# A change to a kernel

A Trainium2 kernel in raw Bass. Each change is traced through the code before it is run; then its result is given, and at the end why.

## The inputs

From the reference program:

~~~python
kernel_name = 'mk_adaln_d1_jaxref_r8_b32f40'
~~~

The reference program's inputs, by name, type and shape:

~~~text
L0_attn_u: float32 [4, 512, 128]
L0_attn_w_in: float32 [384, 128]
L0_attn_b_in: float32 [384]
L0_attn_conv_w: float32 [384, 3]
L0_attn_conv_b: float32 [384]
L0_attn_w1: float32 [64, 33]
L0_attn_b1: float32 [64]
L0_attn_w2: float32 [256, 64]
L0_attn_b2: float32 [256]
L0_attn_filt_bias: float32 [2, 128]
L0_attn_filt_decay: float32 [2, 128]
L0_attn_w_out: float32 [128, 128]
L0_attn_b_out: float32 [128]
L0_ffn_gate_weight: float32 [32, 128]
L0_ffn_e_score_correction_bias: float32 [32]
L0_ffn_experts_gate_up: float32 [32, 128, 128]
L0_ffn_experts_down: float32 [32, 128, 64]
L0_ffn_shared_gate_w: float32 [128, 128]
L0_ffn_shared_up_w: float32 [128, 128]
L0_ffn_shared_down_w: float32 [128, 128]
L0_c: float32 [4, 128]
L0_wmod: float32 [128, 768]
~~~

## The kernel

This version passes the check below. Parts that the changes do not touch are left out, as marked.

~~~python
from contextlib import ExitStack
import concourse.bass as bass
import numpy as np
from concourse import mybir
F32 = mybir.dt.float32
F32R = mybir.dt.float32r
U32 = mybir.dt.uint32
I32 = mybir.dt.int32
ALU = mybir.AluOpType
ACT = mybir.ActivationFunctionType
AX_X = mybir.AxisListType.X
P = 128
B, L, D = 4, 512, 128
NJ = L // P
NT = B * NJ
NK = NJ // 2
LH = L // 2
HB = B // 2
HW = HB * D
STEPS = 4
SLOTS = 3
ORDER = 2
GROUPS = ORDER + 1
EMB, HID = 33, 64
E, TOP_K, N_GROUP, TOPK_GROUP = 32, 6, 8, 4
GS = E // N_GROUP
ROUTED_SCALE = 2.5
INTER = 64
PAIRS = E // 2
NU = PAIRS + 1
EPS = 1e-5
MAX8 = 8
BIG = 3.0e38
FREQ = 10.0
ROUND = 1.5 * 2.0 ** 23
ROOT_BITS = float(0x5F3759DF)
TWO_PI = (6.28125, 1.9340515136718750e-03, 1.2556659146298881e-06)
PI = 3.1415925
LAG = 2
SCALE_AT = ((0, 0), (0, 3))
NORMED_AT = ((0, 2), (0, 5))
TURNED_AT = ((0, 3), (0, 7))
SCALED_AT = ((0, 4), (0, 8))
LOGITS_AT = ((0, 5), (0, 9))
LOGITS_COPIED_AT = ((0, 6), (0, 10))
ROUTE_AT = ((0, 6), (1, 1), (1, 8))
WEIGHTS_TURNED_AT = ((0, 11), (1, 6), (1, 12))
WEIGHTS_COPIED_AT = ((0, 12), (1, 7), (1, 13))
EARLY_CHUNKS = 6
CHUNK = 2
def build(nc, io, out):
    ctx = ExitStack()
    with ctx:
        def sem(name):
            return ctx.enter_context(nc.semaphore(name))
        def sb(name, shape, dt=F32):
            return ctx.enter_context(nc.sbuf_tensor(name, shape, dt))
        def overlay(region, *groups):
            got, most = {}, 0
            for group in groups:
                with ExitStack() as inner:
                    words = 0
                    for name, shape, dt in group:
                        got[name] = inner.enter_context(nc.sbuf_tensor(name, shape, dt))
                        words += int(np.prod(shape[1:]))
                    most = max(most, words)
            sb(region, [P, most + 16])
            return got
        FILTER_ODD, FILTER_EVEN = (7, 1), (6, 0)
        bank = [ctx.enter_context(nc.psum_tensor(f"bank{i}", [P, 512], F32)) for i in range(8)]
        x = sb("x", [P, B, NJ, D])
        fwd_hi = sb("fwd_hi", [P, 2, NK, 2, LH], F32R)
        fwd_lo = sb("fwd_lo", [P, 2, NK, 2, LH], F32R)
        inv_hi = sb("inv_hi", [P, 2, NK, 2, LH], F32R)
        inv_lo = sb("inv_lo", [P, 2, NK, 2, LH], F32R)
        w_hi = sb("w_hi", [P, NU, 3, D], F32R)
        w_lo = sb("w_lo", [P, NU, 3, D], F32R)
        v = sb("v", [P, B, L])
        tok_hi = sb("tok_hi", [P, NJ, B, D], F32R)
        tok_lo = sb("tok_lo", [P, NJ, B, D], F32R)
        w_stage = sb("w_stage", [P, 2, CHUNK, 3, D])
        ident = sb("ident", [P, P])
        w_in_t = sb("w_in_t", [P, GROUPS * D])
# ... lines 84 to 96 left out
        newton = sb("newton", [P, NT])
        c_t = sb("c_t", [P, B])
        silu_c = sb("silu_c", [P, B])
        sign = sb("sign", [P, B])
        big = overlay(
            "region_spectra",
            [("gate_pad", [P, ORDER * B, L + 2], F32), ("h_t", [P, B, L], F32), ("decay", [P, NJ, ORDER * D], F32),
             ("wmod", [P, 6 * D], F32)],
            [("y_hi", [P, SLOTS, 2, 2 * HW], F32R), ("y_lo", [P, SLOTS, 2, 2 * HW], F32R), ("gap", [P, 16], F32),
             ("odd", [P, 2 * HW], F32), ("folded", [P, 2, 2 * HW], F32)],
            [("silu_g", [P, 2, L], F32), ("gated", [P, 2, L], F32), ("act", [P, 2, L], F32),
             ("act_hi", [P, 3, L], F32R), ("act_lo", [P, 3, L], F32R), ("moe_t", [P, L], F32)],
        )
# ... lines 110 to 127 left out
            [("pos_t", [EMB + 1, L], F32), ("w1a", [EMB + 1, HID], F32), ("w2a", [HID + 1, ORDER * D], F32),
             ("wave", [HID + 1, L], F32)],
            [("filt_c", [P, ORDER, NJ, D], F32), ("filt_s", [P, ORDER, NJ, D], F32)],
            [("pick", [2 * E, PAIRS, P], F32R)],
        )
        filt_c, filt_s, pick = filt["filt_c"], filt["filt_s"], filt["pick"]
        gate_pad, h_t, decay, wmod, y_hi, y_lo, odd, folded = (
            big[k] for k in ("gate_pad", "h_t", "decay", "wmod", "y_hi", "y_lo", "odd", "folded"))
        silu_g, gated, act, act_hi, act_lo = (big[k] for k in ("silu_g", "gated", "act", "act_hi", "act_lo"))
        moe_t = big["moe_t"]
        padded, silu_rep, ga, ga_sign, turns, angle = (
            small[k] for k in ("padded", "silu_rep", "ga", "ga_sign", "turns", "angle"))
        y, cross, even_odd = small["y"], small["cross"], small["even_odd"]
        scores, biased, group_max, group_left, group_in = (
            small[k] for k in ("scores", "biased", "group_max", "group_left", "group_in"))
        masked, left, top8, weight_sum, comb = (small[k] for k in ("masked", "left", "top8", "weight_sum", "comb"))
# ... lines 144 to 151 left out
        SA, CA, GA, SB, CB, GB = range(6)
        DECAY, FBIAS, BOUT, CORR = slice(0, 256), slice(256, 512), slice(512, 640), slice(640, 672)
# ... lines 154 to 157 left out
        n_chunks = -(-NU // CHUNK)
# ... lines 159 to 161 left out
        rstd_done, xhat_done, xhat_t, h_t_done = (
            sem(n) for n in ("rstd_done", "xhat_done", "xhat_t", "h_t_done"))
        proj_mm, padded_done, mid_done, gates_done, v_done = (
            sem(n) for n in ("proj_mm", "padded_done", "mid_done", "gates_done", "v_done"))
# ... lines 166 to 168 left out
        w_hi_done, w_lo_done = sem("w_hi_done"), sem("w_lo_done")
        v_t, tok_hi_done, tok_lo_done, odd_mm, even_mm, odd_copied, folded_done, prod_done = (
            sem(n) for n in ("v_t", "tok_hi_done", "tok_lo_done", "odd_mm", "even_mm", "odd_copied", "folded_done",
                             "prod_done"))
        y_done, even_odd_done, y_hi_done, y_lo_done, inv_mm, residual_done = (
            sem(n) for n in ("y_done", "even_odd_done", "y_hi_done", "y_lo_done", "inv_mm", "residual_done"))
        logits_copied = sem("logits_copied")
        attn_mm, x1_done, h2_done, h2_hi_done, h2_lo_done, logits_mm, scores_done, comb_done, comb_tr, comb_t_done = (
            sem(n) for n in ("attn_mm", "x1_done", "h2_done", "h2_hi_done", "h2_lo_done", "logits_mm", "scores_done",
                             "comb_done", "comb_tr", "comb_t_done"))
        gate_mm, up_mm, weight_mm, down_mm, silu_done, gated_done, act_done, act_hi_done, act_lo_done = (
            sem(n) for n in ("gate_mm", "up_mm", "weight_mm", "down_mm", "silu_done", "gated_done", "act_done",
                             "act_hi_done", "act_lo_done"))
# ... lines 182 to 184 left out
        def chunk_units(q):
            return q * CHUNK, min(NU, (q + 1) * CHUNK)
        def unit(b, u):
            return NU * b + u + 1
# ... lines 189 to 192 left out
        def conv_out(m):
            return v[:, m] if m < B else gates[:, (m - B) // B, m % B]
        def step_batches(s):
            return range(HB * (s % 2), HB * (s % 2) + HB)
        def slot(s, kt):
            return (NK * s + kt) % SLOTS
        def slot_reader(s, kt):
            q = NK * s + kt - SLOTS
            return q // NK if q >= 0 else None
        @block.sync
        def _(sp):
# ... lines 204 to 206 left out
            load_x(0)
            sp.dma_start(wmod[:], io["wmod"]).then_inc(mod_in, 16)
            load_x(1)
            sp.dma_start(w1a[:], io["w1a"]).then_inc(filt_in, 16)
# ... lines 211 to 232 left out
        def _(pool):
            chain = [0]
            def link(ins):
                chain[0] += 1
                ins.then_inc(pool_chain, 1)
                pool.wait_ge(pool_chain, chain[0])
            link(nc.gpsimd.memset(padded[:, :, 0:L + 2:L + 1], 0.0))
            link(nc.gpsimd.memset(gate_pad[:, :, 0:L + 2:L + 1], 0.0))
            nc.gpsimd.memset(wave[HID:HID + 1], 1.0).then_inc(zero_done, 1)
            pool.wait_ge(zero_done, 1)
            te = nc.gpsimd
            pool.wait_ge(x_in[B - 1], 16)
            pool.dma_start(fwd_hi[:], io["fwd_hi"].bitcast(F32R)).then_inc(dft_in, 16)
            pool.dma_start(fwd_lo[:], io["fwd_lo"].bitcast(F32R)).then_inc(dft_in, 16)
            pool.dma_start(inv_hi[:], io["inv_hi"].bitcast(F32R)).then_inc(inv_in, 16)
            pool.dma_start(inv_lo[:], io["inv_lo"].bitcast(F32R)).then_inc(inv_in, 16)
            pool.wait_ge(ga_copied, 1)
            link(te.tensor_scalar(ga_sign[:], ga[:], 0.0, 2.0, ALU.is_ge, ALU.mult))
            link(te.tensor_scalar(ga_sign[:], ga_sign[:], -1.0, None, ALU.add))
            link(te.tensor_tensor(ga[:], ga[:], ga_sign[:], ALU.mult))
            link(te.tensor_scalar(ga[:], ga[:], 0.25, None, ALU.max))
            link(te.tensor_tensor(ga[:], ga[:], ga_sign[:], ALU.mult))
            pool.wait_ge(proj_in, 64)
            link(te.tensor_tensor(w_out_g[:], ga[:], w_out_t[:].unsqueeze(1).to_broadcast([P, B, D]), ALU.mult))
            pool.wait_ge(const_in, 32)
            link(te.tensor_tensor(ga[:], ga[:], rows[:, BOUT].unsqueeze(1).to_broadcast([P, B, D]), ALU.mult))
            for b in range(B):
                pool.wait_ge(xhat_done, b + 1)
                te.tensor_tensor(x[:, b], x[:, b], ga[:, b].unsqueeze(1).to_broadcast([P, NJ, D]),
                                 ALU.add).then_inc(ga_done, 1)
            def split_weights(q):
                a, z = chunk_units(q)
                pool.wait_ge(w_hi_done, q + 1)
                te.tensor_tensor(w_lo[:, a:z], w_stage[:, q % 2, 0:z - a], w_hi[:, a:z].bitcast(F32),
                                 ALU.subtract).then_inc(w_lo_done, 1)
            def split_h2(b):
                pool.wait_ge(h2_hi_done, b + 1)
                te.tensor_tensor(h2_lo[:, b], h2[:, b], h2_hi[:, b].bitcast(F32),
                                 ALU.subtract).then_inc(h2_lo_done, 1)
            for q in range(EARLY_CHUNKS):
                split_weights(q)
            for s in range(STEPS):
                for kt in range(NK):
                    q = NK * s + kt
                    pool.wait_ge(y_done, q + 1)
                    if q:
                        pool.wait_ge(y_lo_done, 2 * q)
                    te.tensor_tensor(even_odd[:, 0], y[:, kt, 0], y[:, kt, 1], ALU.add).then_inc(even_odd_done, 1)
                    te.tensor_tensor(even_odd[:, 1], y[:, kt, 0], y[:, kt, 1], ALU.subtract).then_inc(even_odd_done, 1)
                    for par in range(2):
                        pool.wait_ge(even_odd_done, 2 * q + par + 1)
                        pool.wait_ge(y_hi_done, 2 * q + par + 1)
                        te.tensor_tensor(y_lo[:, slot(s, kt), par], even_odd[:, par],
                                         y_hi[:, slot(s, kt), par].bitcast(F32), ALU.subtract).then_inc(y_lo_done, 1)
                if EARLY_CHUNKS + s < n_chunks:
                    split_weights(EARLY_CHUNKS + s)
                if s == STEPS - 1:
                    pool.dma_start(pick[:], io["pick"].bitcast(F32R)).then_inc(pick_in, 16)
            for b in range(HB):
                split_h2(b)
            def experts(b):
                for u in range(NU):
                    pool.wait_ge(act_hi_done, unit(b, u))
                    nc.gpsimd.tensor_tensor(act_lo[:, u % 3], act[:, u % 2], act_hi[:, u % 3].bitcast(F32),
                                            ALU.subtract).then_inc(act_lo_done, 1)
                    if isinstance(b, int) and (b, u) in SCALED_AT:
                        split_h2(HB + SCALED_AT.index((b, u)))
            experts(0)
            with pool.Fori(1, B) as b:
                experts(b)
        @block.scalar
        def _(act_e):
# ... lines 305 to 314 left out
            for j in range(NJ):
                sc.activation(decay[:, j], rows[:, DECAY], ACT.Exp, scale=consts[:, j:j + 1]).then_inc(decay_done, 1)
            act_e.wait_ge(mod_done, 1)
            for b in range(B):
# ... lines 319 to 325 left out
            def project(m):
                g, b, pad = conv_place(m)
                act_e.wait_ge(proj_mm, m + 1)
                if 2 <= m < B:
                    act_e.wait_ge(v_done, m - 1)
                sc.activation(pad[:, 1:L + 1], bank[2 + m % 4][:], ACT.Identity, bias=cols[:, g:g + 1])
                sc.activation(conv_out(m), bank[2 + m % 4][:], ACT.Identity, bias=conv_bias[:, g:g + 1],
                              scale=cols[:, 6 + g:7 + g]).then_inc(mid_done, 1)
# ... lines 334 to 336 left out
            sc.activation(h_hi, h_time[:], ACT.Copy).then_inc(h_hi_done, 1)
            def split_weights(q):
                a, z = chunk_units(q)
                act_e.wait_ge(w_in_sem[q % 2], 16 * (q // 2 + 1))
                sc.activation(w_hi[:, a:z], w_stage[:, q % 2, 0:z - a], ACT.Copy).then_inc(w_hi_done, 1)
            def copy_odd(q, bank_odd):
                act_e.wait_ge(odd_mm, q + 1)
                if q:
                    act_e.wait_ge(folded_done, 2 * q)
                sc.activation(odd[:], bank_odd[:], ACT.Copy).then_inc(odd_copied, 1)
            def split_tokens(s, b):
                act_e.wait_ge(v_t, HB * s + b % HB + 1)
                sc.activation(tok_hi[:, :, b], bank[b % 2][:].rearrange("p (j d) -> p j d", j=NJ),
                              ACT.Copy).then_inc(tok_hi_done, 1)
# ... lines 351 to 356 left out
            for m in range(B, 2 * B):
                project(m)
            for b in range(HB):
                split_tokens(0, b)
            for m in range(2 * B, GROUPS * B):
                project(m)
            for q in range(2, EARLY_CHUNKS):
                split_weights(q)
            def split_spectra(q):
                s, kt = divmod(q, NK)
                if slot_reader(s, kt) is not None:
                    act_e.wait_ge(inv_mm, HB * (slot_reader(s, kt) + 1))
                for par in range(2):
                    act_e.wait_ge(even_odd_done, 2 * q + par + 1)
                    sc.activation(y_hi[:, slot(s, kt), par], even_odd[:, par], ACT.Copy).then_inc(y_hi_done, 1)
            for s in range(STEPS):
                if s >= 2:
# ... lines 374 to 377 left out
                copy_odd(NK + NK * s, bank[2])
                if s == 0:
                    for b in step_batches(1):
                        split_tokens(1, b)
                copy_odd(NK + NK * s + 1, bank[4])
                split_spectra(NK * s)
                if EARLY_CHUNKS + s < n_chunks:
                    split_weights(EARLY_CHUNKS + s)
            split_spectra(NK * STEPS - 1)
            def normalise(b):
                act_e.wait_ge(rstd_done, b + 1)
                for t in range(b * NJ, (b + 1) * NJ):
                    last = sc.activation(xhat[:, t], x_tiles[:, t], ACT.Identity, bias=bias_col[:, t:t + 1],
                                         scale=rstd[:, t:t + 1])
                last.then_inc(xhat_done, 1)
            def scale_by_channel(b):
                act_e.wait_ge(xhat_t, B + b + 1)
                sc.activation(h2[:, b], bank[b if b < HB else 7][:], ACT.Identity, bias=modT[:, SB, b:b + 1],
                              scale=modT[:, CB, b:b + 1]).then_inc(h2_done, 1)
                act_e.wait_ge(h2_done, b + 1)
                sc.activation(h2_hi[:, b], h2[:, b], ACT.Copy).then_inc(h2_hi_done, 1)
            def batch_scores(b):
                return scores[:, b * NJ:(b + 1) * NJ].rearrange("p t e -> p (t e)")
            def logits_out(b):
                act_e.wait_ge(logits_mm, b + 1)
                if b < HB:
                    sc.activation(batch_scores(b), bank[4][:, b * NJ * E:(b + 1) * NJ * E],
                                  ACT.Sigmoid).then_inc(scores_done, 1)
                else:
                    sc.activation(batch_scores(b), bank[7][:, 0:NJ * E], ACT.Copy).then_inc(logits_copied, 1)
                if b == B - 1:
                    act_e.wait_ge(logits_copied, B - HB)
                    late = scores[:, HB * NJ:NT].rearrange("p t e -> p (t e)")
                    sc.activation(late, late, ACT.Sigmoid).then_inc(scores_done, 2)
            def weights_by_expert(b):
                act_e.wait_ge(comb_tr, b + 1)
                sc.activation(comb_t[:, b * L:(b + 1) * L], bank[7 if b else 5][0:2 * E, :],
                              ACT.Copy).then_inc(comb_t_done, 1)
            act_e.wait_ge(y_lo_done, 2 * NK * STEPS)
            for b in range(HB):
                normalise(b)
                scale_by_channel(b)
                logits_out(b)
            weights_by_expert(0)
            def high(b, d):
                act_e.wait_ge(act_done, unit(b, d))
                u = d % NU
                last_user = before(u, 3) + d - u
                if not isinstance(b, int) or NU * b + last_user >= 0:
                    act_e.wait_ge(down_mm, unit(b, last_user))
                sc.activation(act_hi[:, u % 3], act[:, u % 2], ACT.Copy).then_inc(act_hi_done, 1)
            def moe_sum(b):
                act_e.wait_ge(down_mm, unit(b, -1))
                sc.activation(moe_t[:], bank[6][:], ACT.Copy, scale=modT[:, GB, bass.ds(b - 1, 1)]).then_inc(moe_done, 1)
            def experts(b, first):
                for u in range(NU):
                    act_e.wait_ge(gate_mm, unit(b, u))
                    sc.activation(silu_g[:, u % 2], bank[u % 2][:], ACT.Silu).then_inc(silu_done, 1)
                    if u >= 1 or not first:
                        high(b, u - 1)
                    if u == LAG and not first:
                        moe_sum(b)
                    if isinstance(b, int):
                        if (b, u) in NORMED_AT:
                            normalise(HB + NORMED_AT.index((b, u)))
                        if (b, u) in SCALED_AT:
                            scale_by_channel(HB + SCALED_AT.index((b, u)))
                        if (b, u) in LOGITS_COPIED_AT:
                            logits_out(HB + LOGITS_COPIED_AT.index((b, u)))
                        if (b, u) in WEIGHTS_COPIED_AT:
                            weights_by_expert(1 + WEIGHTS_COPIED_AT.index((b, u)))
# ... lines 449 to 455 left out
        def _(dve):
            ve = nc.vector
            chain = [0]
            def link(ins):
                chain[0] += 1
                ins.then_inc(dve_chain, 1)
                dve.wait_ge(dve_chain, chain[0])
            def tile_stats(b):
                for t in range(b * NJ, (b + 1) * NJ):
                    last = ve.bn_stats(stats[:, t], x_tiles[:, t])
                link(last)
                for t in range(b * NJ, (b + 1) * NJ):
                    last = ve.bn_aggr(mv[:, t], stats[:, t])
                link(last)
            def norm_scale(at):
                link(ve.tensor_scalar(var_eps[:, at], mv[:, at, 1], EPS, None, ALU.add))
                link(ve.tensor_scalar(rstd[:, at].bitcast(I32), var_eps[:, at].bitcast(I32), -0.5, ROOT_BITS,
                                      ALU.mult, ALU.add))
                for step in range(3):
                    link(ve.tensor_tensor(newton[:, at], rstd[:, at], rstd[:, at], ALU.mult))
                    link(ve.scalar_tensor_tensor(newton[:, at], newton[:, at], -0.5, var_eps[:, at], ALU.mult, ALU.mult))
                    last = ve.scalar_tensor_tensor(rstd[:, at], newton[:, at], 1.5, rstd[:, at], ALU.add, ALU.mult)
                    if step < 2:
                        link(last)
                return last
# ... lines 481 to 520 left out
            def outer_taps(m):
                g, b, pad = conv_place(m)
                dst = conv_out(m)
                dve.wait_ge(mid_done, m + 1)
                link(ve.scalar_tensor_tensor(dst, pad[:, 0:L], cols[:, 3 + g:4 + g], dst, ALU.mult, ALU.add))
                ve.scalar_tensor_tensor(dst, pad[:, 2:L + 2], cols[:, 9 + g:10 + g], dst,
                                        ALU.mult, ALU.add).then_inc(v_done if m < B else gates_done, 1)
            def fold(q, bank_even):
                dve.wait_ge(even_mm, q + 1)
                dve.wait_ge(odd_copied, q + 1)
                ve.tensor_tensor(folded[:, 0], bank_even[:], odd[:], ALU.add).then_inc(folded_done, 1)
                ve.tensor_tensor(folded[:, 1], bank_even[:], odd[:], ALU.subtract).then_inc(folded_done, 1)
                dve.wait_ge(folded_done, 2 * q + 2)
            def rotate(kt):
                two = lambda a: a.rearrange("p (n d) -> p n d", n=ORDER)
                for side in range(2):
                    hc, hs = (two(folded[:, side, i * HW:(i + 1) * HW]) for i in ((0, 1), (1, 0))[side])
                    i = 2 * kt + side
                    cos, sin, neg = (consts[:, 4 * a + i:4 * a + i + 1] for a in (1, 2, 3))
                    ve.tensor_scalar(filt_c[:, :, i], hc, cos, None, ALU.mult)
                    link(ve.tensor_scalar(filt_s[:, :, i], hs, cos, None, ALU.mult))
                    ve.scalar_tensor_tensor(filt_c[:, :, i], hs, sin, filt_c[:, :, i], ALU.mult, ALU.add)
                    ve.scalar_tensor_tensor(filt_s[:, :, i], hc, neg, filt_s[:, :, i], ALU.mult,
                                            ALU.add).then_inc(filt_done, 1)
            def split_tokens(s, b):
                dve.wait_ge(tok_hi_done, HB * s + b % HB + 1)
                ve.tensor_tensor(tok_lo[:, :, b], bank[b % 2][:].rearrange("p (j d) -> p j d", j=NJ),
                                 tok_hi[:, :, b].bitcast(F32), ALU.subtract).then_inc(tok_lo_done, 1)
            def multiply_spectra(s, kt):
                n, q = s // 2, NK * s + kt
                shape = [P, 2, 2 * HB, D]
                tiles = lambda a: a.rearrange("p i (r d) -> p i r d", d=D)
                f = lambda a: a[:, n, 2 * kt:2 * kt + 2].unsqueeze(2).to_broadcast(shape)
                if s:
                    dve.wait_ge(even_odd_done, 2 * (q - NK) + 2)
                ve.tensor_tensor(tiles(y[:, kt]), tiles(folded[:]), f(filt_c), ALU.mult)
                ve.tensor_tensor(tiles(cross[:]), tiles(folded[:]), f(filt_s), ALU.mult).then_inc(prod_done, 1)
            def add_products(s, kt):
                dve.wait_ge(prod_done, NK * s + kt + 1)
                for side in range(2):
                    for i in range(2):
                        dst = y[:, kt, side, i * HW:(i + 1) * HW]
                        last = ve.tensor_tensor(dst, dst, cross[:, side, (1 - i) * HW:(2 - i) * HW],
                                                ALU.subtract if i == side else ALU.add)
                last.then_inc(y_done, 1)
            def gate(s, b):
                by_parity = lambda a: a.rearrange("p (m par) -> p par m", par=2)
                dve.wait_ge(inv_mm, HB * s + b % HB + 1)
                ve.tensor_tensor(by_parity(v[:, b]), bank[6 + b % 2][:].rearrange("p (par m) -> p par m", par=2),
                                 by_parity(gates[:, s // 2, b]), ALU.mult).then_inc(v_done, 1)
            def residual(b):
                dve.wait_ge(attn_mm, b + 1)
                dve.wait_ge(ga_done, b + 1)
                ve.tensor_tensor(x[:, b].rearrange("p j d -> p (j d)"), bank[2 + b % 2][:],
                                 x[:, b].rearrange("p j d -> p (j d)"), ALU.add).then_inc(x1_done, 1)
            def second_norm(b):
                at = slice(b * NJ, (b + 1) * NJ)
                dve.wait_ge(x1_done, b + 1)
                tile_stats(b)
                link(norm_scale(at))
                ve.scalar_tensor_tensor(bias_col[:, at], mv[:, at, 0], -1.0, rstd[:, at],
                                        ALU.mult, ALU.mult).then_inc(rstd_done, 1)
            def route_groups(b):
                at = slice(b * NJ, (b + 1) * NJ)
                dve.wait_ge(scores_done, b + 1)
                link(ve.tensor_tensor(biased[:, at], scores[:, at], rows[:, CORR].unsqueeze(1).to_broadcast([P, NJ, E]),
                                      ALU.add))
                link(ve.tensor_reduce(group_max[:, at, 0:N_GROUP], biased[:, at].rearrange("p t (g s) -> p t g s", g=N_GROUP),
                                      AX_X, ALU.max))
                for t in range(b * NJ, (b + 1) * NJ):
                    last = ve.max(top8[:, t], group_max[:, t])
                link(last)
                for t in range(b * NJ, (b + 1) * NJ):
                    last = ve.match_replace(group_left[:, t], top8[:, t], group_max[:, t], -BIG)
                link(last)
                link(ve.tensor_scalar(group_in[:, at], group_left[:, at, 0:N_GROUP], -BIG, None, ALU.is_equal))
            def route_experts(b):
                at = slice(b * NJ, (b + 1) * NJ)
                for s in range(GS):
                    last = ve.copy_predicated(masked[:, at, s:E:GS], group_in[:, at].bitcast(U32), biased[:, at, s:E:GS])
                link(last)
                for t in range(b * NJ, (b + 1) * NJ):
                    last = ve.max(top8[:, t], masked[:, t])
                link(last)
                for t in range(b * NJ, (b + 1) * NJ):
                    last = ve.match_replace(left[:, t], top8[:, t], masked[:, t], -BIG)
                link(last)
            def route_weights(b):
                at = slice(b * NJ, (b + 1) * NJ)
                link(ve.scalar_tensor_tensor(scores[:, at], left[:, at, 0:E], -BIG, scores[:, at], ALU.is_equal, ALU.mult))
                link(ve.tensor_reduce(weight_sum[:, at], scores[:, at], AX_X, ALU.add))
                link(ve.tensor_scalar(weight_sum[:, at], weight_sum[:, at], 1e-20, None, ALU.add))
                link(ve.reciprocal(weight_sum[:, at], weight_sum[:, at]))
                link(ve.scalar_tensor_tensor(scores[:, at], scores[:, at], ROUTED_SCALE,
                                             weight_sum[:, at].unsqueeze(2).to_broadcast([P, NJ, E]), ALU.mult, ALU.mult))
                link(ve.tensor_copy(comb[:, at, 0], scores[:, at]))
                ve.tensor_tensor(comb[:, at, 1], scores[:, at], comb[:, at, 0].bitcast(F32),
                                 ALU.subtract).then_inc(comb_done, 1)
# ... lines 619 to 621 left out
                if kt:
                    dve.wait_ge(filt_done, 2 * kt)
                fold(kt, bank[FILTER_EVEN[kt]])
                rotate(kt)
            for b in range(HB):
                split_tokens(0, b)
            for m in range(B, GROUPS * B):
                outer_taps(m)
            dve.wait_ge(filt_done, 2 * NK)
            dve.wait_ge(ga_done, B)
            dve.wait_ge(gates_done, ORDER * B)
            for s in range(STEPS):
                for kt in range(NK):
                    if NK * s + kt:
                        dve.wait_ge(y_done, NK * s + kt)
                    fold(NK + NK * s + kt, bank[3 + 2 * kt])
                    multiply_spectra(s, kt)
                    if s + kt == 0:
                        for b in step_batches(1):
                            split_tokens(1, b)
                    if s and kt == NK - 1:
                        for b in step_batches(s - 1):
                            gate(s - 1, b)
                    add_products(s, kt)
                if 1 <= s < STEPS - 1:
                    for b in step_batches(s + 1):
                        split_tokens(s + 1, b)
            for b in range(HB):
                residual(b)
                second_norm(b)
            dve.wait_ge(y_lo_done, 2 * NK * STEPS)
            ve.memset(group_max[:], BIG)
            ve.memset(masked[:, :, 0:E], 0.0)
            link(ve.memset(masked[:, :, E:E + 2], BIG))
            for b in range(HB, B):
                gate(STEPS - 1, b)
            for b in range(HB, B):
                residual(b)
            route_groups(0)
            route_experts(0)
            route_weights(0)
            def output(b):
                dve.wait_ge(moe_tr, b)
                done = x[:, bass.ds(b - 1, 1)].rearrange("p o j d -> p (o j d)")
                ve.tensor_tensor(done, bank[7][:], done, ALU.add).then_inc(out_done, 1)
            def experts(b, first):
                for u in range(NU):
                    dve.wait_ge(silu_done, unit(b, u))
                    dve.wait_ge(up_mm, unit(b, u))
                    if u < PAIRS:
                        ve.tensor_tensor(gated[:, u % 2], bank[2 + u % 2][:], silu_g[:, u % 2],
                                         ALU.mult).then_inc(gated_done, 1)
                        if not first or u >= 2:
                            dve.wait_ge(act_lo_done, unit(b, before(u, 2)))
                        dve.wait_ge(weight_mm, PAIRS * b + u + 1)
                        dve.wait_ge(gated_done, PAIRS * b + u + 1)
                        ve.tensor_tensor(act[:, u % 2], bank[4 + u % 2][:], gated[:, u % 2],
                                         ALU.mult).then_inc(act_done, 1)
                    else:
                        dve.wait_ge(act_lo_done, unit(b, before(u, 2)))
                        ve.tensor_tensor(act[:, u % 2], bank[2 + u % 2][:], silu_g[:, u % 2],
                                         ALU.mult).then_inc(act_done, 1)
                    if u == LAG + 2 and not first:
                        output(b)
                    if isinstance(b, int):
                        if (b, u) in SCALE_AT:
                            second_norm(HB + SCALE_AT.index((b, u)))
                        for r, (rb, ru) in enumerate(ROUTE_AT):
                            for step, route in enumerate((route_groups, route_experts, route_weights)):
                                if (b, u) == (rb, ru + step):
                                    route(1 + r)
            experts(0, True)
            experts(1, False)
# ... lines 695 to 698 left out
        def _(pe):
            te = nc.tensor
            def three(dst, stat, mov, start, stop):
                (sh, sl), (mh, ml) = stat, mov
                te.matmul(dst, sl, mh, start=start, stop=False)
                te.matmul(dst, sh, ml, start=False, stop=False)
                return te.matmul(dst, sh, mh, start=False, stop=stop)
            def halves(hi, lo, *at):
                return hi[at], lo[at]
            pe.wait_ge(mod_in, 16)
# ... lines 709 to 718 left out
            pe.wait_ge(mod_done, 1)
            te.matmul(bank[6][0:HID, :], w1a[:], pos_t[:], start=True, stop=True).then_inc(z_mm, 1)
            pe.wait_ge(proj_in, 64)
            def turn_norm(b, norm):
                late = norm and b >= HB
                pe.wait_ge(xhat_done, norm * B + b + 1)
                if not norm and b >= 2:
                    pe.wait_ge(h_t_done, b - 1)
                if late and b > HB:
                    pe.wait_ge(logits_copied, b - HB)
                for j in range(NJ):
                    last = te.transpose(bank[7 if late else b % 2][:, j * P:(j + 1) * P], xhat[:, b * NJ + j], ident[:])
                last.then_inc(xhat_t, 1)
            def project(m):
                g, b, _ = conv_place(m)
                if m < B:
                    pe.wait_ge(h_t_done, b + 1)
                else:
                    pe.wait_ge(mid_done, m - 3)
                te.matmul(bank[2 + m % 4][:], w_in_t[:, g * D:(g + 1) * D], h_t[:, b], start=True,
                          stop=True).then_inc(proj_mm, 1)
            def forward(even, odd_bank, kt, moving):
                for par, dst, done in ((1, odd_bank, odd_mm), (0, even, even_mm)):
# ... lines 742 to 777 left out
            def step_forward(s):
                b = step_batches(s)[0]
                pe.wait_ge(tok_lo_done, HB * (s + 1))
                for kt in range(NK):
                    if s:
                        pe.wait_ge(folded_done, 2 * (NK * s + kt) + 2)
                    else:
                        pe.wait_ge(mid_done, GROUPS * B - 2 + 2 * kt)
                    forward(bank[3 + 2 * kt], bank[2 + 2 * kt], kt, lambda t: (tok_hi[:, t, b:b + HB], tok_lo[:, t, b:b + HB]))
            def back(s, b):
                i = b % HB
                if s:
                    pe.wait_ge(v_done, B + HB * (s - 1) + i + 1)
                for par in range(2):
                    for kt in range(NK):
                        pe.wait_ge(y_lo_done, 2 * (NK * s + kt) + par + 1)
                        for part in range(2):
                            at = slice(part * HW + i * D, part * HW + (i + 1) * D)
                            last = three(bank[6 + i][:, par * LH:(par + 1) * LH],
                                         halves(y_hi, y_lo, slice(None), slot(s, kt), par, at),
                                         halves(inv_hi, inv_lo, slice(None), par, kt, part),
                                         kt + part == 0, kt + part == NK)
                last.then_inc(inv_mm, 1)
            def attention_out(b):
                pe.wait_ge(v_done, (ORDER * B) + b + 1)
                pe.wait_ge(ga_done, b + 1)
                if b >= 2:
                    pe.wait_ge(x1_done, b - 1)
                for j in range(NJ):
                    last = te.matmul(bank[2 + b % 2][:, j * D:(j + 1) * D], v[:, b, j * P:(j + 1) * P], w_out_g[:, b],
                                     start=True, stop=True)
                last.then_inc(attn_mm, 1)
            def logits(b):
                pe.wait_ge(h2_done, b + 1)
                if b == 1:
                    pe.wait_ge(scores_done, b)
                for j in range(NJ):
                    dst = bank[4][:, (b * NJ + j) * E:(b * NJ + j + 1) * E] if b < HB else bank[7][:, j * E:(j + 1) * E]
                    last = te.matmul(dst, h2[:, b, j * P:(j + 1) * P], gate_w_t[:], start=True, stop=True)
                last.then_inc(logits_mm, 1)
            def weights_by_expert(b):
                pe.wait_ge(comb_done, b + 1)
                if b == 1:
                    pe.wait_ge(logits_copied, B - HB)
                if b >= 2:
                    pe.wait_ge(comb_t_done, b)
                    pe.wait_ge(out_done, 1)
                for j in range(NJ):
                    last = te.transpose(bank[7 if b else 5][0:2 * E, j * P:(j + 1) * P],
                                        comb[:, b * NJ + j].rearrange("p a e -> p (a e)").bitcast(F32), ident[:])
                last.then_inc(comb_tr, 1)
# ... lines 829 to 839 left out
            for b in range(HB):
                attention_out(b)
            back(STEPS - 1, HB)
            pe.wait_ge(late_in, 16)
            turn_norm(0, 1)
            back(STEPS - 1, HB + 1)
            logits(0)
            for b in range(HB, B):
                attention_out(b)
            turn_norm(1, 1)
            logits(1)
            weights_by_expert(0)
            pe.wait_ge(x1_done, B)
            pe.wait_ge(scores_done, HB)
            pe.wait_ge(comb_t_done, 1)
            pe.wait_ge(h2_lo_done, 1)
            pe.wait_ge(pick_in, 16)
            def down(b, d):
                u = d % NU
                if u == 0 and (not isinstance(b, int) or b > 0):
                    pe.wait_ge(moe_done, b)
                pe.wait_ge(act_lo_done, unit(b, d))
                three(bank[6][:], halves(w_hi, w_lo, slice(None), u, 2), (act_hi[:, u % 3], act_lo[:, u % 3]),
                      u == 0, u == NU - 1).then_inc(down_mm, 1)
            def turn_sum(b):
                pe.wait_ge(moe_done, b)
                if isinstance(b, int) and b == 1:
                    pe.wait_ge(comb_t_done, 2)
                for j in range(NJ):
                    last = te.transpose(bank[7][:, j * P:(j + 1) * P], moe_t[:, j * P:(j + 1) * P], ident[:])
                last.then_inc(moe_tr, 1)
            def experts(b, first):
                tokens = (h2_hi[:, bass.ds(b, 1)].rearrange("p o l -> p (o l)"),
                          h2_lo[:, bass.ds(b, 1)].rearrange("p o l -> p (o l)"))
                for u in range(NU):
                    if not first or u >= 2:
                        pe.wait_ge(act_done, unit(b, before(u, 2)))
                    if first:
                        pe.wait_ge(w_lo_done, u // CHUNK + 1)
                    three(bank[u % 2][:], halves(w_hi, w_lo, slice(None), u, 0), tokens, True, True).then_inc(gate_mm, 1)
                    if u < PAIRS:
                        te.matmul(bank[4 + u % 2][:], pick[:, u], comb_t[:, bass.ds(b * L, L)], start=True,
                                  stop=True).then_inc(weight_mm, 1)
                    three(bank[2 + u % 2][:], halves(w_hi, w_lo, slice(None), u, 1), tokens, True, True).then_inc(up_mm, 1)
                    if not first or u >= LAG:
                        down(b, u - LAG)
                    if u == LAG + 1 and not first:
                        turn_sum(b)
                    if isinstance(b, int):
                        if (b, u) in TURNED_AT:
                            turn_norm(HB + TURNED_AT.index((b, u)), 1)
                        if (b, u) in LOGITS_AT:
                            logits(HB + LOGITS_AT.index((b, u)))
                        if (b, u) in WEIGHTS_TURNED_AT:
                            weights_by_expert(1 + WEIGHTS_TURNED_AT.index((b, u)))
            experts(0, True)
            pe.wait_ge(comb_t_done, 2)
            pe.wait_ge(h2_lo_done, 2)
            experts(1, False)
            pe.wait_ge(comb_t_done, B)
            pe.wait_ge(h2_lo_done, B)
            with pe.Fori(2, B) as b:
# ... lines 902 to 905 left out
def kernel(**inputs):
# ... lines 907 to 931 left out
    arrays = {
# ... lines 933 to 941 left out
        "gate_w_t": g["ffn_gate_weight"].T, "pick": _np.tile(_np.repeat(_np.eye(E, dtype=f), INTER, 1), (2, 1)).reshape(2 * E, PAIRS, P),
# ... lines 943 to 946 left out
    for name, a in arrays.items():
        feed[f"in_{name}"] = _np.ascontiguousarray(a)
        args[name] = nc.dram_tensor(f"in_{name}", a.shape, _mybir.dt.from_np(a.dtype), kind="ExternalInput").ap()
    out = nc.dram_tensor("out_0", (B, L, D), _mybir.dt.float32, kind="ExternalOutput").ap()
# ... lines 951 to 954 left out
~~~

## The check

Each version is built for the chip and then run in the instruction-level simulator with its race detector on. The run must end, and the outputs must be finite and agree with the reference within bounds. A version can fail by a data race, a semaphore race, a deadlock, NaN or inf, wrong values, a read of memory that it has not written, or a refusal by the build. The simulator fills memory that was never written with NaN and refuses most reads of bytes that still belong to an earlier tile.

## Change 1, to the kernel above

~~~diff
--- before.py
+++ after.py
@@ -37,16 +37,17 @@
 TWO_PI = (6.28125, 1.9340515136718750e-03, 1.2556659146298881e-06)
 PI = 3.1415925
 LAG = 2
-SCALE_AT = ((0, 0), (0, 3))
-NORMED_AT = ((0, 2), (0, 5))
-TURNED_AT = ((0, 3), (0, 7))
-SCALED_AT = ((0, 4), (0, 8))
-LOGITS_AT = ((0, 5), (0, 9))
-LOGITS_COPIED_AT = ((0, 6), (0, 10))
+STATS_AT, SCALE_AT = ((0, 0), (0, 1)), (0, 2)
+NORMED_AT = ((0, 3), (0, 5))
+TURNED_AT = ((0, 4), (0, 7))
+SCALED_AT = ((0, 5), (0, 8))
+LOGITS_AT = ((0, 6), (0, 9))
+LOGITS_COPIED_AT = ((0, 7), (0, 10))
 ROUTE_AT = ((0, 6), (1, 1), (1, 8))
 WEIGHTS_TURNED_AT = ((0, 11), (1, 6), (1, 12))
 WEIGHTS_COPIED_AT = ((0, 12), (1, 7), (1, 13))
-EARLY_CHUNKS = 6
+LATE_CHUNKS_AT = ((0, 1), (0, 2), (0, 4))
+EARLY_CHUNKS = 2
 CHUNK = 2
 def build(nc, io, out):
     ctx = ExitStack()
@@ -73,8 +74,12 @@
         fwd_lo = sb("fwd_lo", [P, 2, NK, 2, LH], F32R)
         inv_hi = sb("inv_hi", [P, 2, NK, 2, LH], F32R)
         inv_lo = sb("inv_lo", [P, 2, NK, 2, LH], F32R)
-        w_hi = sb("w_hi", [P, NU, 3, D], F32R)
-        w_lo = sb("w_lo", [P, NU, 3, D], F32R)
+        weights = overlay(
+            "region_weights",
+            [("w_hi", [P, NU, 3, D], F32R), ("w_lo", [P, NU, 3, D], F32R)],
+            [("not_used", [P, 2 * NU * 3 * D - ORDER * B * (L + 2)], F32), ("gate_pad", [P, ORDER * B, L + 2], F32)],
+        )
+        w_hi, w_lo, gate_pad = (weights[k] for k in ("w_hi", "w_lo", "gate_pad"))
         v = sb("v", [P, B, L])
         tok_hi = sb("tok_hi", [P, NJ, B, D], F32R)
         tok_lo = sb("tok_lo", [P, NJ, B, D], F32R)
@@ -100,7 +105,7 @@
         sign = sb("sign", [P, B])
         big = overlay(
             "region_spectra",
-            [("gate_pad", [P, ORDER * B, L + 2], F32), ("h_t", [P, B, L], F32), ("decay", [P, NJ, ORDER * D], F32),
+            [("h_t", [P, B, L], F32), ("decay", [P, NJ, ORDER * D], F32),
              ("wmod", [P, 6 * D], F32)],
             [("y_hi", [P, SLOTS, 2, 2 * HW], F32R), ("y_lo", [P, SLOTS, 2, 2 * HW], F32R), ("gap", [P, 16], F32),
              ("odd", [P, 2 * HW], F32), ("folded", [P, 2, 2 * HW], F32)],
@@ -131,8 +136,8 @@
             [("pick", [2 * E, PAIRS, P], F32R)],
         )
         filt_c, filt_s, pick = filt["filt_c"], filt["filt_s"], filt["pick"]
-        gate_pad, h_t, decay, wmod, y_hi, y_lo, odd, folded = (
-            big[k] for k in ("gate_pad", "h_t", "decay", "wmod", "y_hi", "y_lo", "odd", "folded"))
+        h_t, decay, wmod, y_hi, y_lo, odd, folded = (
+            big[k] for k in ("h_t", "decay", "wmod", "y_hi", "y_lo", "odd", "folded"))
         silu_g, gated, act, act_hi, act_lo = (big[k] for k in ("silu_g", "gated", "act", "act_hi", "act_lo"))
         moe_t = big["moe_t"]
         padded, silu_rep, ga, ga_sign, turns, angle = (
@@ -172,7 +177,7 @@
                              "prod_done"))
         y_done, even_odd_done, y_hi_done, y_lo_done, inv_mm, residual_done = (
             sem(n) for n in ("y_done", "even_odd_done", "y_hi_done", "y_lo_done", "inv_mm", "residual_done"))
-        logits_copied = sem("logits_copied")
+        logits_copied, tables_done = sem("logits_copied"), sem("tables_done")
         attn_mm, x1_done, h2_done, h2_hi_done, h2_lo_done, logits_mm, scores_done, comb_done, comb_tr, comb_t_done = (
             sem(n) for n in ("attn_mm", "x1_done", "h2_done", "h2_hi_done", "h2_lo_done", "logits_mm", "scores_done",
                              "comb_done", "comb_tr", "comb_t_done"))
@@ -263,6 +268,8 @@
             def split_weights(q):
                 a, z = chunk_units(q)
                 pool.wait_ge(w_hi_done, q + 1)
+                if z * 3 * D > 2 * NU * 3 * D - ORDER * B * (L + 2) - NU * 3 * D:
+                    pool.wait_ge(gates_done, ORDER * B)
                 te.tensor_tensor(w_lo[:, a:z], w_stage[:, q % 2, 0:z - a], w_hi[:, a:z].bitcast(F32),
                                  ALU.subtract).then_inc(w_lo_done, 1)
             def split_h2(b):
@@ -284,10 +291,16 @@
                         pool.wait_ge(y_hi_done, 2 * q + par + 1)
                         te.tensor_tensor(y_lo[:, slot(s, kt), par], even_odd[:, par],
                                          y_hi[:, slot(s, kt), par].bitcast(F32), ALU.subtract).then_inc(y_lo_done, 1)
-                if EARLY_CHUNKS + s < n_chunks:
-                    split_weights(EARLY_CHUNKS + s)
+                if 1 <= s < STEPS - 1:
+                    split_weights(EARLY_CHUNKS + s - 1)
                 if s == STEPS - 1:
                     pool.dma_start(pick[:], io["pick"].bitcast(F32R)).then_inc(pick_in, 16)
+            pool.wait_ge(y_lo_done, 2 * NK * STEPS)
+            link(te.memset(group_max[:], BIG))
+            link(te.memset(masked[:, :, 0:E], 0.0))
+            te.memset(masked[:, :, E:E + 2], BIG).then_inc(tables_done, 1)
+            for q in range(EARLY_CHUNKS + 2, n_chunks - len(LATE_CHUNKS_AT)):
+                split_weights(q)
             for b in range(HB):
                 split_h2(b)
             def experts(b):
@@ -295,6 +308,8 @@
                     pool.wait_ge(act_hi_done, unit(b, u))
                     nc.gpsimd.tensor_tensor(act_lo[:, u % 3], act[:, u % 2], act_hi[:, u % 3].bitcast(F32),
                                             ALU.subtract).then_inc(act_lo_done, 1)
+                    if isinstance(b, int) and (b, u) in LATE_CHUNKS_AT:
+                        split_weights(n_chunks - len(LATE_CHUNKS_AT) + LATE_CHUNKS_AT.index((b, u)))
                     if isinstance(b, int) and (b, u) in SCALED_AT:
                         split_h2(HB + SCALED_AT.index((b, u)))
             experts(0)
@@ -360,8 +375,6 @@
                 split_tokens(0, b)
             for m in range(2 * B, GROUPS * B):
                 project(m)
-            for q in range(2, EARLY_CHUNKS):
-                split_weights(q)
             def split_spectra(q):
                 s, kt = divmod(q, NK)
                 if slot_reader(s, kt) is not None:
@@ -381,9 +394,11 @@
                         split_tokens(1, b)
                 copy_odd(NK + NK * s + 1, bank[4])
                 split_spectra(NK * s)
-                if EARLY_CHUNKS + s < n_chunks:
-                    split_weights(EARLY_CHUNKS + s)
+                if s < STEPS - 1:
+                    split_weights(2 + s)
             split_spectra(NK * STEPS - 1)
+            for q in range(STEPS + 1, n_chunks - len(LATE_CHUNKS_AT)):
+                split_weights(q)
             def normalise(b):
                 act_e.wait_ge(rstd_done, b + 1)
                 for t in range(b * NJ, (b + 1) * NJ):
@@ -414,11 +429,12 @@
                 sc.activation(comb_t[:, b * L:(b + 1) * L], bank[7 if b else 5][0:2 * E, :],
                               ACT.Copy).then_inc(comb_t_done, 1)
             act_e.wait_ge(y_lo_done, 2 * NK * STEPS)
-            for b in range(HB):
-                normalise(b)
-                scale_by_channel(b)
-                logits_out(b)
-            weights_by_expert(0)
+            normalise(0)
+            normalise(1)
+            scale_by_channel(0)
+            logits_out(0)
+            scale_by_channel(1)
+            logits_out(1)
             def high(b, d):
                 act_e.wait_ge(act_done, unit(b, d))
                 u = d % NU
@@ -433,11 +449,15 @@
                 for u in range(NU):
                     act_e.wait_ge(gate_mm, unit(b, u))
                     sc.activation(silu_g[:, u % 2], bank[u % 2][:], ACT.Silu).then_inc(silu_done, 1)
+                    if first and u == 0:
+                        weights_by_expert(0)
                     if u >= 1 or not first:
                         high(b, u - 1)
                     if u == LAG and not first:
                         moe_sum(b)
                     if isinstance(b, int):
+                        if (b, u) in LATE_CHUNKS_AT:
+                            split_weights(n_chunks - len(LATE_CHUNKS_AT) + LATE_CHUNKS_AT.index((b, u)))
                         if (b, u) in NORMED_AT:
                             normalise(HB + NORMED_AT.index((b, u)))
                         if (b, u) in SCALED_AT:
@@ -574,12 +594,10 @@
                 ve.tensor_tensor(x[:, b].rearrange("p j d -> p (j d)"), bank[2 + b % 2][:],
                                  x[:, b].rearrange("p j d -> p (j d)"), ALU.add).then_inc(x1_done, 1)
             def second_norm(b):
-                at = slice(b * NJ, (b + 1) * NJ)
-                dve.wait_ge(x1_done, b + 1)
-                tile_stats(b)
+                at = slice(b * NJ, (b + 2) * NJ)
                 link(norm_scale(at))
                 ve.scalar_tensor_tensor(bias_col[:, at], mv[:, at, 0], -1.0, rstd[:, at],
-                                        ALU.mult, ALU.mult).then_inc(rstd_done, 1)
+                                        ALU.mult, ALU.mult).then_inc(rstd_done, 2)
             def route_groups(b):
                 at = slice(b * NJ, (b + 1) * NJ)
                 dve.wait_ge(scores_done, b + 1)
@@ -625,39 +643,38 @@
                 rotate(kt)
             for b in range(HB):
                 split_tokens(0, b)
-            for m in range(B, GROUPS * B):
+            for m in (B, B + 1):
                 outer_taps(m)
             dve.wait_ge(filt_done, 2 * NK)
             dve.wait_ge(ga_done, B)
-            dve.wait_ge(gates_done, ORDER * B)
             for s in range(STEPS):
                 for kt in range(NK):
                     if NK * s + kt:
                         dve.wait_ge(y_done, NK * s + kt)
                     fold(NK + NK * s + kt, bank[3 + 2 * kt])
-                    multiply_spectra(s, kt)
-                    if s + kt == 0:
-                        for b in step_batches(1):
-                            split_tokens(1, b)
                     if s and kt == NK - 1:
                         for b in step_batches(s - 1):
                             gate(s - 1, b)
+                    multiply_spectra(s, kt)
+                    if s + kt == 0 or (1 <= s < STEPS - 1 and kt == NK - 1):
+                        for b in step_batches(s + 1):
+                            split_tokens(s + 1, b)
                     add_products(s, kt)
-                if 1 <= s < STEPS - 1:
-                    for b in step_batches(s + 1):
-                        split_tokens(s + 1, b)
+                if s < STEPS - 1:
+                    for m in (B + 2 + 2 * s, B + 3 + 2 * s):
+                        outer_taps(m)
             for b in range(HB):
                 residual(b)
-                second_norm(b)
-            dve.wait_ge(y_lo_done, 2 * NK * STEPS)
-            ve.memset(group_max[:], BIG)
-            ve.memset(masked[:, :, 0:E], 0.0)
-            link(ve.memset(masked[:, :, E:E + 2], BIG))
+            for b in range(HB):
+                dve.wait_ge(x1_done, b + 1)
+                tile_stats(b)
+            second_norm(0)
             for b in range(HB, B):
                 gate(STEPS - 1, b)
+            dve.wait_ge(tables_done, 1)
+            route_groups(0)
             for b in range(HB, B):
                 residual(b)
-            route_groups(0)
             route_experts(0)
             route_weights(0)
             def output(b):
@@ -684,8 +701,11 @@
                     if u == LAG + 2 and not first:
                         output(b)
                     if isinstance(b, int):
-                        if (b, u) in SCALE_AT:
-                            second_norm(HB + SCALE_AT.index((b, u)))
+                        if (b, u) in STATS_AT:
+                            dve.wait_ge(x1_done, HB + STATS_AT.index((b, u)) + 1)
+                            tile_stats(HB + STATS_AT.index((b, u)))
+                        if (b, u) == SCALE_AT:
+                            second_norm(HB)
                         for r, (rb, ru) in enumerate(ROUTE_AT):
                             for step, route in enumerate((route_groups, route_experts, route_weights)):
                                 if (b, u) == (rb, ru + step):
@@ -797,6 +817,8 @@
                                          halves(y_hi, y_lo, slice(None), slot(s, kt), par, at),
                                          halves(inv_hi, inv_lo, slice(None), par, kt, part),
                                          kt + part == 0, kt + part == NK)
+                    if par == 0 and (s, b) == (STEPS - 1, B - 1):
+                        logits(0)
                 last.then_inc(inv_mm, 1)
             def attention_out(b):
                 pe.wait_ge(v_done, (ORDER * B) + b + 1)
@@ -843,15 +865,10 @@
             pe.wait_ge(late_in, 16)
             turn_norm(0, 1)
             back(STEPS - 1, HB + 1)
-            logits(0)
             for b in range(HB, B):
                 attention_out(b)
             turn_norm(1, 1)
             logits(1)
-            weights_by_expert(0)
-            pe.wait_ge(x1_done, B)
-            pe.wait_ge(scores_done, HB)
-            pe.wait_ge(comb_t_done, 1)
             pe.wait_ge(h2_lo_done, 1)
             pe.wait_ge(pick_in, 16)
             def down(b, d):
@@ -877,10 +894,16 @@
                     if first:
                         pe.wait_ge(w_lo_done, u // CHUNK + 1)
                     three(bank[u % 2][:], halves(w_hi, w_lo, slice(None), u, 0), tokens, True, True).then_inc(gate_mm, 1)
+                    if first and u == 0:
+                        pe.wait_ge(x1_done, B)
+                    three(bank[2 + u % 2][:], halves(w_hi, w_lo, slice(None), u, 1), tokens, True, True).then_inc(up_mm, 1)
+                    if first and u == 0:
+                        weights_by_expert(0)
+                        pe.wait_ge(scores_done, HB)
+                        pe.wait_ge(comb_t_done, 1)
                     if u < PAIRS:
                         te.matmul(bank[4 + u % 2][:], pick[:, u], comb_t[:, bass.ds(b * L, L)], start=True,
                                   stop=True).then_inc(weight_mm, 1)
-                    three(bank[2 + u % 2][:], halves(w_hi, w_lo, slice(None), u, 1), tokens, True, True).then_inc(up_mm, 1)
                     if not first or u >= LAG:
                         down(b, u - LAG)
                     if u == LAG + 1 and not first:
~~~

### Trace

1. Hunks in order.
- Constants: SCALE_AT becomes one point (0,2), STATS_AT is new, the NORMED/TURNED/SCALED/LOGITS points move, LATE_CHUNKS_AT is new, EARLY_CHUNKS goes from 6 to 2.
- `gate_pad` moves from region_spectra to the tail of a new region_weights, over `w_lo`.
- New semaphore `tables_done`.
- Pool: gates_done wait in `split_weights`, chunk schedule moved, three memsets taken over from DVE, late chunks in `experts`.
- ACT: chunk schedule, order of normalise/scale/logits, `weights_by_expert(0)` at u==0, late chunks.
- DVE: `second_norm` covers two batches, outer_taps spread over the steps, gate before multiply_spectra, tokens split earlier, stats points.
- PE: logits(0) inside `back`, removed waits, up matmul before weight matmul, `weights_by_expert(0)` at u==0.

2. Overlay bytes. One `w` is 17*3*128 = 6528 words, two are 13056. `gate_pad` is 8*514 = 4112 words. `not_used` has 8944 words, so gate_pad occupies 8944..13056. w_lo occupies 6528..13056, so gate_pad begins at w_lo word 2416. The code's limit is 2*6528-4112-6528 = 2416, and a chunk ends at z*384. q=0 gives 768, q=1 1536, q=2 z=6 gives 2304, q=3 z=8 gives 3072 > 2416. Thus q>=3 waits. w_hi ends at 6528, below gate_pad. `[P, n]` padding could shift by a few bytes, but 2304 leaves 112 words. Closed. Space grows by 64 bytes of region, and region_spectra can only shrink.

3. Are there readers of gate_pad after gates_done reaches 8? `outer_taps` is the last reader, each m in 4..11 incrementing gates_done. The second instruction of each carries the increment; the first is linked. Projection's writers and mid taps precede through mid_done. Closed.

4. Removing gate_pad from region_spectra shifts h_t, decay and wmod to its start, while group two begins with y_hi (3*2*512 = 3072 words), y_lo (3072), gap 16, odd 512, folded 1024. h_t is 2048 words, decay 4*256 = 1024, wmod 768; total 3840. Previously gate_pad occupied 0..4112, h_t 4112..6160, decay 6160..7184, wmod 7184..7952. Now h_t lies under y_hi 0..2048, decay under y_hi 2048..3072, wmod under y_lo 0..768. Odd begins at 6160, folded at 6672, so neither now meets the old group. First y_hi write is split_spectra(0), on ACT after all project calls, which wait for proj_mm of all 12 m; the PE read h_t there, so that is ordered. decay is read for filter construction before the forward filter matmuls; h_hi precedes them. even_odd_done ≥1 follows y_done, which follows DVE filt work. wmod is read by PE before mod_done. y_lo slot 0 is written by Pool after y_done as well. Closed.

5. Early folding formerly used gate_pad space? odd/folded formerly overlaid decay and wmod; now they are free. Safe.

6. Weight chunks: n_chunks = 9, late 3, so q 6,7,8 are late. ACT order: 0,1 (left-out lines, formerly 0..1 since range began at 2), then s=0,1,2 give 2,3,4, then range(5,6) gives 5, then 6,7,8 at (0,1),(0,2),(0,4). Pool order: 0,1; s=1,2 give 2,3; range(4,6) gives 4,5; then 6,7,8. Both cover every chunk in order.
ACT's wait on w_in_sem[q%2] needs sync's load of chunk q, which reuses the stage after w_lo_done of q-2 (sync lines left out). ACT q=2 at s=0 needs Pool 0: done. ACT q=3 at s=1 needs Pool 1: done. ACT q=4 at s=2 needs Pool 2, at s=1: fine. ACT q=5 after the loop needs Pool 3 (s=2): fine. q=6 needs Pool 4, after the memsets.

7. Does Pool 3 at s=2 with gates_done 8 deadlock? outer_taps for s=0 covers m=6,7; s=1 m=8,9; s=2 m=10,11. Pool at the end of s=2 needs DVE's tail of s=2, reached after add_products(2,1). DVE reaches it needing y_done(5), folds for s=2 and gate(1), which need ACT and PE; gate(1) also needs Pool's y_lo of s=1, which Pool posted before this wait. No cycle.

8. Gates consumers: gate(s-1,b) reads gates[:, (s-1)//2, b]. gate(0,{0,1}) at s=1 needs m=4,5: done before the loop. gate(1,{2,3}) at s=2 needs m=6,7: tail of s=0. gate(2,{0,1}) at s=3 needs m=8,9: tail of s=1. gate(3,{2,3}) needs m=10,11: tail of s=2. Completion: the removed `gates_done` wait ordered these on DVE, and the Trainium skill page on VectorE says the drain does not make a same-engine read-after-write safe without a semaphore or an intervening operation. Is there another wait that covers it? For m=5, several waits follow, but on other engines' semaphores: does one imply DVE's completion? Each following `link` waits on dve_chain for a later DVE instruction; ordered completion on the queue is strict FIFO. After outer_taps(5) comes `fold` with folded_done waits at `dve.wait_ge(folded_done, 2 * q + 2)`: a later DVE instruction's completion. Under FIFO completion, outer_taps(5) is then done. Semaphore-wise, waiting on a later increment from the same in-order engine establishes it. m=6,7 at s=0 tail are followed by fold(4) similarly, m=8,9 by folds of step 2, m=10,11 by folds of step 3. Closed.

9. Outer_taps at s tail reads `mid_done` ≥ m+1. ACT project m=8..11 precedes ACT's step loop. PE project(m≥4) waits `mid_done, m - 3`, from ACT. No dependence on DVE's step loop. Closed. PE banks: step_forward(0) uses banks 2..5 after mid_done 10 and 12, unchanged.

10. Gate before multiply_spectra: `gate` waits inv_mm for HB*(s-1)+b%HB+1, needing PE back(s-1). That needs y_lo_done of step s-1, from Pool and ACT. Pool's step s-1 completes needing add_products(s-1,1), done. ACT's copies y_hi for q=2(s-1)+1: `split_spectra(NK*s)` is printed; the odd one sits in left-out lines or at the next step (s-1,1's split before copy_odd). DVE fold of (s,1) needs odd_copied 2+2s+2, that is `copy_odd(NK + NK*s + 1)`, after those. ACT's split_spectra(NK*s) follows copy_odd(…+1) and needs even_odd from add_products(s,0): DVE has issued that already. split_spectra slot q=2s waits inv_mm of the reader: q-3 = 2s-3, step s-2, already done. But PE order: does PE run back(s-1) after step_forward(s)? forward(s,1) waits folded_done 2*(2s+1)+2 = 4s+4; DVE fold(2+2s) is q+1 folds -> 2*(2s+3) = 4s+6 available. So PE reaches back whichever side it lies. Gate(s-1) in the prior version sat after multiply_spectra, which needs nothing from PE. Closed as equivalent.

11. Token splits at s=1,2 now precede add_products(s,1). They wait tok_hi_done HB*(s+1)+…, where ACT's split_tokens(s+1) waits v_t, from PE transposing v after gate(s-1): v_done. ACT's place: lines 374-377 under `if s >= 2` hold it probably, `split_tokens(s,b)` at the head of step s, before copy_odd of s. DVE in step 1 waiting for tok_hi of step 2: ACT must pass step 1's tail: copy_odd(5), split_spectra(2), split_weights(3). split_spectra(2) needs even_odd for q=2, from y_done 3: issued. split_weights(3) needs stage 1 freed by Pool chunk 1: done. ACT then enters step 2; the left-out lines there may include split_spectra(2*s-1)=3, which needs add_products(1,1), now behind DVE's token split. The order in those lines decides.

12. Old order: gate, add_products(1,1), split tokens. Left-out lines 374-377 are four lines after `if s >= 2:`; the body must include a for loop over split_tokens (2 lines), and `if s: split_spectra(NK * s - 1)` (2 lines). That arithmetic suggests tokens first, since `if s >= 2:` opens and its body comes first. The final `split_spectra(NK*STEPS - 1)` after the loop fits. The body of the printed `if s >= 2` would be the token split, then the spectra. ACT then does tokens before needing y_done 4. The TensorE side (to_tokens) is also left out: turning tokens s+1 needs v_done from gate(s-1), and must precede back(s), which awaits y_lo. Plausible; no printed line contradicts it.

13. Tables: group_max and masked lie in `small`, overlaid with y, cross, even_odd. Pool waits y_lo_done 16 before memset, which ends even_odd readers except ACT's y_hi, preceding y_lo. y readers are Pool's even_odd ops and, before y_done, add_products, and cross readers are add_products, before y_done. The first two memsets are linked; the third carries tables_done. Scores writing by ACT follows y_lo_done 16. DVE waits tables_done before route_groups(0). `stats`, `mv` locations are left out. DVE now runs residual and tile_stats without the y_lo wait, as before.

14. PE logits(0) inside back(3,3): b==B-1 is 3, i=1, HB+1=3, matched after par 0, before par 1. It writes bank 4, while back writes bank 6+1. It waits h2_done 1, needing turn_norm(0,1) earlier and ACT normalise(0), normalise(1), scale(0). rstd_done reaches 2 from second_norm(0), after residuals 0,1, attention_out(0,1): all before. No cycle. In back, does par 1 start=True clear par 0's bits? That is bank 7 as before, par 0 already complete. DVE route_groups(0) needs scores_done 1, after gate(3,2) and gate(3,3), which need inv_mm: no cycle. Residual(2),(3) follow route_groups.

15. ACT: scale(1) needs xhat_t B+2, turn_norm(1), after attention_out(2,3), which wait x1_done 1,2 and v_done from gates. Good. logits(1) waits scores_done 1. Bank 4 scores for b=1: ACT reads bank 4 cols for b=0 first, closed. PE experts(0): gate u=0 into bank 0: bank 0 was read by ACT scale(0); bank 0 and 1 readers finish at h2_done; h2_lo_done 1 covers bank 0, and logits(1) waited h2_done 2 for bank 1. Up into bank 2 waits x1_done B, covering residuals on 2 and 3. Bank 5 takes weights_by_expert(0) transposes, then weight u=1; u=0 uses bank 4 after scores_done HB. Bank 5's last forward user fold is done. comb_t_done 1 is waited before pick. `comb_t`'s place is unknown, its write after gate_mm 1 is later than before.

16. Is h2 batch 0 only needed? tokens 0, yes. ACT: Silu(0) waits gate_mm 1, needing w_lo_done 1, then weights_by_expert(0) waits comb_tr 1, which needs comb_done 1 from route_weights(0), before DVE experts. silu_g, gated and act lie at the start of region_spectra, over y_hi: silu_g 0..1024, gated, act to 3072, act_hi 3072..4608 over y_lo. ACT's silu write after PE gate(0), which follows back(3,3); ordered by gate_mm.

17. Late chunks: PE u=12 needs w_lo_done 7 (chunk 6), at ACT (0,1), Pool (0,1). Pool (0,1) waits w_hi_done 7, given by ACT at u=1 after high(0). Pool's act_lo for u=1 needs ACT u=2's high(1), and ACT at u=2 waits gate_mm 3, needing act_done 1: no dependence on Pool's late chunk. ACT chunk 8 at u=4 needs stage 0 freed by Pool chunk 6 at u=1, fine; chunk 7 at u=2 needs Pool 5, fine.

18. DVE stats at (0,0),(0,1), second_norm(2) at (0,2) increments rstd_done to 4. second_norm `at` is slice(8,16). ACT normalise(2) at u=3, (3) at u=5. Rstd waits b+1=3,4: a single +2 meets both. turn_norm(2) at PE u=4 waits xhat_done 7; ACT u=3 needs gate_mm 4, already issued. scale(2) at ACT u=5 waits xhat_t; PE's u=4 posts it after gate_mm 5, needing act_done 3. ACT u=5 waits gate_mm 6, after PE's u=4 turn. logits(2) PE u=6 waits h2_done 3 from ACT u=5, whose gate_mm 6 is issued. logits_out(2) at ACT u=7 waits logits_mm 3. turn_norm(3) at u=7 waits logits_copied 1: ACT u=7 executes after gate_mm 8, issued earlier at PE u=7. xhat_done 8 came at ACT u=5. scale(3) at u=8, logits at 9, copied at 10, as before. scores_done 3,4 come at ACT u=10, while DVE ROUTE_AT (0,6) waits scores_done 2+... for route(1), b=1: scores_done 2, fine.

19. rstd semaphore order on normalise(0): rstd_done 2 arrives once. tile_stats(0), (1) link, so second_norm's reads are ordered. xhat for 2 and 3 is written by slot t, independent.

20. Weighing. Riskiest is gate_pad under w_lo, closed by `pool.wait_ge(gates_done, ORDER * B)` for q>=3. Some risk remains in left-out token lines. The forecast is a pass.

Verdict before the run: it passes the check (chance of passing: 77 in 100).

### Result

The version passed the check.

## Why change 1 passed

A near version deadlocked:

~~~text
DeadlockException: Deadlock detected!
simulate(): machine quiescent with 50 timeline(s) still parked — deadlock:
  core 0 I-1146: parked on SemWait { wait: SyncWait { sync_type: semaphore, id: 150, ant_name: Some("odd_copied"), wait_mode: sem_ge_imm, wait_value: Some(5), wait_reg: None }, receive_overhead_ns: 7 }
  core 0 I-149: parked on SemWait { wait: SyncWait { sync_type: semaphore, id: 143, ant_name: Some("w_hi_done"), wait_mode: sem_ge_imm, wait_value: Some(3), wait_reg: None }, receive_overhead_ns: 35 }
[cut]
~~~

From that version to this one (the hunks that bear on the fault; 5 others are left out):

~~~diff
--- before.py
+++ after.py
@@ -47,5 +47,6 @@
 WEIGHTS_TURNED_AT = ((0, 11), (1, 6), (1, 12))
 WEIGHTS_COPIED_AT = ((0, 12), (1, 7), (1, 13))
-EARLY_CHUNKS = 3
+LATE_CHUNKS_AT = ((0, 1), (0, 2), (0, 4))
+EARLY_CHUNKS = 2
 CHUNK = 2
 def build(nc, io, out):
@@ -268,5 +269,5 @@
                 a, z = chunk_units(q)
                 pool.wait_ge(w_hi_done, q + 1)
-                if q >= EARLY_CHUNKS:
+                if z * 3 * D > 2 * NU * 3 * D - ORDER * B * (L + 2) - NU * 3 * D:
                     pool.wait_ge(gates_done, ORDER * B)
                 te.tensor_tensor(w_lo[:, a:z], w_stage[:, q % 2, 0:z - a], w_hi[:, a:z].bitcast(F32),
@@ -291,6 +292,6 @@
                         te.tensor_tensor(y_lo[:, slot(s, kt), par], even_odd[:, par],
                                          y_hi[:, slot(s, kt), par].bitcast(F32), ALU.subtract).then_inc(y_lo_done, 1)
-                if s == STEPS - 2:
-                    split_weights(EARLY_CHUNKS)
+                if 1 <= s < STEPS - 1:
+                    split_weights(EARLY_CHUNKS + s - 1)
                 if s == STEPS - 1:
                     pool.dma_start(pick[:], io["pick"].bitcast(F32R)).then_inc(pick_in, 16)
~~~

The weak point is Pool's in-order queue. `split_weights(q)` starts with `pool.wait_ge(w_hi_done, q + 1)`, and every chunk in `for q in range(EARLY_CHUNKS)` stands ahead of all `even_odd` work. ACT copies chunk 2 only through `split_weights(2 + s)` at s = 0, after `split_spectra(0)`, whose first wait is `even_odd_done` 1.

In the near version `EARLY_CHUNKS = 3` put chunk 2 in that loop. Pool waited for `w_hi_done` 3 and ACT for `even_odd_done` 1, each ahead of the other's increment. The message prints the `w_hi_done` wait at 3. The `odd_copied` wait at 5 is likely DVE in `fold(4, ...)`, since `copy_odd(4, bank[2])` comes after ACT's blocked instruction. ACT's own parked wait is not printed; it follows from the order of ACT's code.

Here `EARLY_CHUNKS = 2` leaves chunks 0 and 1 before the loop. Chunk 2 is taken by `split_weights(EARLY_CHUNKS + s - 1)` at s = 1, after Pool has posted what ACT needs. The new size test also lets chunk 2 skip `gates_done`: its end, word 2304, lies below `gate_pad`'s start at word 2416 of `w_lo`. Chunk 3 waits at s = 2, where DVE's tail completes `gates_done` without further Pool work.

The rule comes from the code: a wait may not precede, on its own queue, work that its increment needs.

On a chip. No chip run of this version is shown, and a pass in the simulator leaves that open.

The trace in hindsight. The forecast was right. Steps 6 and 7 carried it: the chunk order on both engines, and chunk 3's `gates_done` wait at s = 2. Step 6 tested the stage buffers but not whether Pool's wait for `w_hi_done` before the loop could block `even_odd_done`, the cycle that the near version met; its listed order contains the answer. Step 2's recount, 2304 against 2416, holds. One clause of step 8 is loose: of the waits after `outer_taps(5)`, `filt_done` is DVE's own semaphore, though it is incremented by earlier work in `rotate` and so does not cover those taps. Steps 11 and 12 rested on left-out ACT and token-turning lines, and step 12 guessed that `split_tokens` stands before `split_spectra`; the pass shows that the order there does not deadlock. Steps 4 and 6 also leaned on left-out producers and loads.

To carry over. When a change moves work split between two in-order engines ahead of a loop, check for each moved wait that its producer does not stand, on the other engine, after a wait that only the loop's own work can meet.
